# A change to a kernel

A Trainium2 kernel in Tile for eight cores. Each change is traced through the code before it is run; then its result is given, and at the end why.

## The inputs

From the reference program:

~~~python
kernel_name = 'mk_decoder_postln_d1_seqx_r4_041e54'
~~~

The reference program's inputs, by name, type and shape, before any split over the cores:

~~~text
x: bfloat16 [64, 128, 256]
ctx_1024: bfloat16 [64, 128, 256]
L0_attn_w_in: bfloat16 [768, 256]
L0_attn_w_out: bfloat16 [256, 256]
L0_xattn_Wq: bfloat16 [256, 256]
L0_xattn_bq: bfloat16 [256]
L0_xattn_Wk: bfloat16 [256, 256]
L0_xattn_bk: bfloat16 [256]
L0_xattn_Wv: bfloat16 [256, 256]
L0_xattn_bv: bfloat16 [256]
L0_xattn_Wo: bfloat16 [256, 256]
L0_xattn_bo: bfloat16 [256]
L0_ffn_Wr: bfloat16 [256, 8]
L0_ffn_br: bfloat16 [8]
L0_ffn_W1: bfloat16 [8, 256, 1024]
L0_ffn_b1: bfloat16 [8, 1024]
L0_ffn_W2: bfloat16 [8, 1024, 256]
L0_ffn_b2: bfloat16 [8, 256]
~~~

## The kernel

This version passes the check below. Lines that stand in the diff are not repeated here, as marked.

~~~python
import math
import concourse.bass as bass
from concourse import mybir
from concourse.masks import make_identity
BF = mybir.dt.bfloat16
F32 = mybir.dt.float32
I32 = mybir.dt.int32
U32 = mybir.dt.uint32
AF = mybir.ActivationFunctionType
ALU = mybir.AluOpType
AX = mybir.AxisListType
GRP = [list(range(8))]
CAP = 1229
NST = 10
ALL = ("core_a", "core_b", "hbm")
def input_shard_spec():
    return {
        "x": (ALL, None, None),
        "ctx_1024": (ALL, None, None),
        "L0_ffn_W1": (ALL, None, None),
        "L0_ffn_b1": (ALL, None),
# ... lines 22 to 27 stand in the diff
    V, S, T, G = nc.vector, nc.scalar, nc.tensor, nc.gpsimd
    import contextlib
    es = contextlib.ExitStack()
    with es:
        const = es.enter_context(tc.sbuf_pool(name="const", bufs=1))
        big = es.enter_context(tc.sbuf_pool(name="big", bufs=1))
        wk = es.enter_context(tc.sbuf_pool(name="wk", bufs=3))
# ... lines 35 to 72 stand in the diff
        V.tensor_copy(out=modd[:], in_=par_i[:])
        mev = const.tile([128, 1], F32, name="mev")
# ... lines 75 to 258 stand in the diff
        V.tensor_tensor(out=ex[:], in0=lg[:], in1=mx[:, :, 0:1].broadcast_to([128, 8, 8]), op=ALU.subtract)
        S.activation(out=ex[:], in_=ex[:], func=AF.Exp)
        sme = big.tile([128, 8], F32, name="sme")
        V.tensor_reduce(out=sme[:], in_=ex[:], axis=AX.X, op=ALU.add)
        V.reciprocal(out=sme[:], in_=sme[:])
        mif = big.tile([128, 8, 2], F32, name="mif")
        V.tensor_copy(out=mif[:], in_=mi[:, :, 0:2])
        o1 = big.tile([128, 8, 8], F32, name="o1")
        o2 = big.tile([128, 8, 8], F32, name="o2")
        iob = io8[:].unsqueeze(1).broadcast_to([128, 8, 8])
        V.tensor_tensor(out=o1[:], in0=iob, in1=mif[:, :, 0:1].broadcast_to([128, 8, 8]), op=ALU.is_equal)
        V.tensor_tensor(out=o2[:], in0=iob, in1=mif[:, :, 1:2].broadcast_to([128, 8, 8]), op=ALU.is_equal)
        V.tensor_tensor(out=o1[:], in0=o1[:], in1=o2[:], op=ALU.add)
        V.tensor_tensor(out=ex[:], in0=ex[:], in1=sme[:].unsqueeze(2).broadcast_to([128, 8, 8]), op=ALU.mult)
        V.tensor_tensor(out=ex[:], in0=ex[:], in1=o1[:], op=ALU.mult)
        gs = big.tile([128, 8, 8], F32, name="gs")
        V.scalar_tensor_tensor(out=gs[:].rearrange("p e j -> p j e"), in0=o1[:], scalar=-1.0, in1=ex[:], op0=ALU.add, op1=ALU.add)
        gv = big.tile([128, 8, 8], F32, name="gv")
        x2all = dram.tile([8192, 256], BF, name="x2all")
        with tc.collective(replica_groups=GRP, shared_outs=[gv[:], x2all[:]], sems=2) as cc:
            s1, s2 = cc.sems
            n1 = cc.remote_dma_broadcast_einops(gv[:], gs[:], remote_sem=s1, rearrange="R p S j -> S p R j")
            n2 = cc.remote_dma_broadcast_einops(x2all[:], x2b[:], remote_sem=s2, repeat="R p j d -> S (R j p) d")
# ... lines 282 to 288 stand in the diff
        G.iota(kio[:], pattern=[[1, TT]], base=0, channel_multiplier=0, allow_small_or_imprecise_dtypes=True)
        lo = sm.tile([128, 1], F32, name="lo")
        V.memset(lo[:], 0.0)
        hi = None
        for r in range(6):
            step = 2.0 ** (-4 * (r + 1))
            th = sm.tile([128, TT], F32, name="th")
            V.tensor_scalar(out=th[:], in0=kio[:], scalar1=step, scalar2=lo[:], op0=ALU.mult, op1=ALU.add)
            cmp = moe.tile([128, TT, 64], BF, name="cmp", bufs=2)
            V.tensor_tensor(out=cmp[:], in0=g64.unsqueeze(1).broadcast_to([128, TT, 64]), in1=th[:].unsqueeze(2).broadcast_to([128, TT, 64]), op=ALU.is_ge)
            cp = sm.tile([128, TT], F32, name="cp")
# ... lines 300 to 306 stand in the diff
            V.tensor_scalar(out=ge[:, 1:TT], in0=pc[:, 1:TT], scalar1=float(CAP), scalar2=None, op0=ALU.is_ge, op1=ALU.add, accum_out=nk[:])
            lo2 = sm.tile([128, 1], F32, name="lo")
            V.tensor_scalar(out=lo2[:], in0=nk[:], scalar1=step, scalar2=lo[:], op0=ALU.mult, op1=ALU.add)
            lo = lo2
        hi = sm.tile([128, 1], F32, name="hi")
        V.tensor_scalar(out=hi[:], in0=lo[:], scalar1=2.0 ** -24, scalar2=None, op0=ALU.add)
        sel = moe.tile([128, 2, 64], BF, name="sel")
        V.tensor_scalar(out=sel[:, 0, :], in0=g64, scalar1=hi[:], scalar2=None, op0=ALU.is_ge)
# ... lines 315 to 322 stand in the diff
        zz = const.tile([128, 128], F32, name="zz")
        V.memset(zz[:], 0.0)
        inc = moe.tile([128, 128], F32, name="inc")
        V.tensor_tensor_scan(out=inc[:], data0=pt2[:], data1=zz[:], initial=0.0, op0=ALU.add, op1=ALU.add)
        pos = moe.tile([128, 128], F32, name="pos")
        V.tensor_tensor(out=pos[:], in0=inc[:], in1=pt2[:], op=ALU.subtract)
        V.tensor_tensor(out=pos[:], in0=pos[:], in1=pt1[:], op=ALU.add)
        V.scalar_tensor_tensor(out=pos[:], in0=pos[:], scalar=-8192.0, in1=self_, op0=ALU.add, op1=ALU.mult)
        pq = moe.tile([128, 64], F32, name="pq")
        V.tensor_tensor(out=pq[:], in0=pos[:, 0:64], in1=pos[:, 64:128], op=ALU.add)
        V.tensor_scalar(out=pq[:], in0=pq[:], scalar1=8192.0, scalar2=None, op0=ALU.add)
        over = moe.tile([128, 64], F32, name="over")
        V.tensor_scalar(out=over[:], in0=pq[:], scalar1=float(CAP), scalar2=8192.0, op0=ALU.is_ge, op1=ALU.mult)
        pi = moe.tile([128, 64], I32, name="pi")
        V.tensor_tensor(out=pi[:], in0=pq[:], in1=over[:], op=ALU.add)
        ai = moe.tile([128, 64], I32, name="ai")
        V.tensor_scalar(out=ai[:], in0=pi[:], scalar1=7, scalar2=None, op0=ALU.logical_shift_right)
        bi = moe.tile([128, 64], I32, name="bi")
        V.tensor_scalar(out=bi[:], in0=pi[:], scalar1=127, scalar2=None, op0=ALU.bitwise_and)
        af = moe.tile([128, 64], BF, name="af")
        V.tensor_copy(out=af[:], in_=ai[:])
        bf_ = moe.tile([128, 64], BF, name="bf_")
        V.tensor_copy(out=bf_[:], in_=bi[:])
        ioa = const.tile([128, NST], BF, name="ioa")
        G.iota(ioa[:], pattern=[[1, NST]], base=0, channel_multiplier=0, allow_small_or_imprecise_dtypes=True)
        iob_ = const.tile([128, 128], BF, name="iob_")
        G.iota(iob_[:], pattern=[[1, 128]], base=0, channel_multiplier=0, allow_small_or_imprecise_dtypes=True)
        ioc = const.tile([128, 64], BF, name="ioc")
        G.iota(ioc[:], pattern=[[1, 64]], base=1, channel_multiplier=0, allow_small_or_imprecise_dtypes=True)
        ghi = moe.tile([128, 64], BF, name="ghi")
        V.tensor_copy(out=ghi[:], in_=g64)
        glo = moe.tile([128, 64], BF, name="glo")
        V.tensor_tensor(out=glo[:], in0=g64, in1=ghi[:], op=ALU.subtract)
        rh = moe.tile([128, 64, 4, NST], BF, name="rh")
        eqA = moe.tile([128, 64, NST], BF, name="eqA")
        V.tensor_tensor(out=eqA[:], in0=af[:].unsqueeze(2).broadcast_to([128, 64, NST]), in1=ioa[:].unsqueeze(1).broadcast_to([128, 64, NST]), op=ALU.is_equal)
# ... lines 359 to 365 stand in the diff
            for cc_ in range(16):
                col = q4 * 16 + cc_
                T.matmul(pl_[:], lhsT=ob[:, cc_, :], rhs=rh[:, col, :, :], start=(col == 0), stop=(col == 63))
        tl = moe.tile([128, 4, NST], F32, name="tl")
        V.tensor_copy(out=tl[:], in_=pl_[:])
        tok_f = moe.tile([128, NST], F32, name="tok_f")
        V.scalar_tensor_tensor(out=tok_f[:], in0=tl[:, 1, :], scalar=128.0, in1=tl[:, 0, :], op0=ALU.mult, op1=ALU.add)
        V.tensor_scalar(out=tok_f[:], in0=tok_f[:], scalar1=-128.0, scalar2=None, op0=ALU.add)
        gidx = moe.tile([128, NST], I32, name="gidx")
        V.tensor_scalar(out=gidx[:], in0=tok_f[:], scalar1=0.0, scalar2=None, op0=ALU.max)
        inval = moe.tile([128, NST], F32, name="inval")
        V.tensor_scalar(out=inval[:], in0=tok_f[:], scalar1=0.0, scalar2=100000.0, op0=ALU.is_lt, op1=ALU.mult)
        sidx = moe.tile([128, NST], I32, name="sidx")
        V.tensor_tensor(out=sidx[:], in0=tok_f[:], in1=inval[:], op=ALU.add)
        gate = moe.tile([128, NST], F32, name="gate")
        V.tensor_tensor(out=gate[:], in0=tl[:, 2, :], in1=tl[:, 3, :], op=ALU.add)
        xgT = moe.tile([128, 2, NST * 128], BF, name="xgT")
# ... lines 383 to 405 stand in the diff
            n1 = cc.remote_dma_broadcast_einops(ysum[:], yd[:], remote_sem=s1, reduce="R (S j p) d -> S p j d", op=ALU.add, sizes={"j": 8, "p": 128})
            cc.wait_inc(s1, n1, acquire=[ysum[:]], acquire_for_writing=[yd[:]])
        fin = moe.tile([128, 8, 256], BF, name="fin")
        every = moe.tile([128, 8, 8, 256], BF, name="every")
# ... lines 410 to 416 stand in the diff
                ns.append(cc.remote_dma_broadcast_einops(every[:, j], fin[:, j, :], remote_sem=cc.sems[j], repeat="R p d -> S p R d"))
            for j in range(8):
                cc.wait_inc(cc.sems[j], ns[j], acquire=[every[:, j]])
        for j in range(8):
            nc.sync.dma_start(out=out[:, :, :].rearrange("(r a) s d -> a s r d", a=8)[j], in_=every[:, j])
~~~

## The check

Each version is built for the chip and then run in the instruction-level simulator with its race detector on. The run must end, and the outputs must be finite and agree with the reference within bounds. A version can fail by a data race, a semaphore race, a deadlock, NaN or inf, wrong values, a read of memory that it has not written, or a refusal by the build. The simulator fills memory that was never written with NaN and refuses most reads of bytes that still belong to an earlier tile. Tile gives a tile its slot at its first write; tiles of one tag take their slots in the order in which the code first writes them, while other ready work may be reordered; a deadlock over slots is found when the kernel is built.

## Change 1, to the kernel above

~~~diff
--- before.py
+++ after.py
@@ -22,6 +22,75 @@
         "L0_ffn_W2": (ALL, None, None),
         "L0_ffn_b2": (ALL, None),
     }
+class Ops:
+    XLAT = 0.22
+    SLAT = {"P": 0.0, "A": 0.0, "D": 0.06, "G": 0.06}
+    def __init__(self, pool):
+        self.pool = pool
+        self.ops = {}
+        self.order = []
+    def add(self, name, eng, deps, fn, acq=None, uses=None, last=True, rel=0.0):
+        self.ops[name] = dict(name=name, eng=eng, deps=list(deps), fn=fn, acq=acq, uses=uses, last=last, rel=rel)
+        self.order.append(name)
+    def run(self):
+        ops, names = self.ops, self.order
+        idx = {n: k for k, n in enumerate(names)}
+        succ = {n: [] for n in names}
+        for n in names:
+            for d in ops[n]["deps"]:
+                succ[d].append(n)
+        prio = {}
+        def pr(n):
+            if n not in prio:
+                prio[n] = min(ops[n]["eng"].values()) + max([self.XLAT + pr(m) for m in succ[n]], default=0.0)
+            return prio[n]
+        for n in names:
+            pr(n)
+        free = {"A": 0.0, "D": 0.0, "P": 0.0, "G": 0.0}
+        res = {"b": {k: 0.0 for k in range(4)}, "s": {k: 0.0 for k in range(2)}}
+        held, done, bank_of, tiles = {}, {}, {}, {}
+        todo = set(names)
+        while todo:
+            best = None
+            for n in todo:
+                o = ops[n]
+                if any(d not in done for d in o["deps"]):
+                    continue
+                slot_t = 0.0
+                if o["acq"]:
+                    fr = res[o["acq"]]
+                    if not fr:
+                        continue
+                    slot = min(fr, key=lambda k: fr[k])
+                    slot_t = fr[slot]
+                for e, dur in o["eng"].items():
+                    t = max(free[e], o["rel"], slot_t)
+                    for d in o["deps"]:
+                        td, ed = done[d]
+                        t = max(t, td + (self.SLAT[e] if ed == e else self.XLAT))
+                    key = (round(t / 0.15), -prio[n], t + dur, idx[n])
+                    if best is None or key < best[0]:
+                        best = (key, n, e, t, dur)
+            _, n, e, t, dur = best
+            o = ops[n]
+            todo.discard(n)
+            arg = None
+            if o["acq"]:
+                fr = res[o["acq"]]
+                slot = min(fr, key=lambda k: fr[k])
+                del fr[slot]
+                bank_of[n] = (o["acq"], slot)
+                tag = o["acq"] + str(slot)
+                arg = lambda shape, dt, tag=tag: self.pool.tile(shape, dt, name="ps_" + tag, tag=tag, bufs=1)
+            elif o["uses"]:
+                arg = tiles[o["uses"]]
+            tiles[n] = o["fn"](e, arg)
+            free[e] = t + dur
+            done[n] = (t + dur, e)
+            if o["uses"] and o["last"]:
+                kind, slot = bank_of[o["uses"]]
+                res[kind][slot] = t + dur + self.XLAT
+        self.length = max(t for t, _ in done.values())
 def kernel(tc, ins, outs):
     nc = tc.nc
     out = outs[0]
@@ -35,38 +104,40 @@
         sm = es.enter_context(tc.sbuf_pool(name="sm", bufs=4))
         att_es = contextlib.ExitStack()
         att = att_es.enter_context(tc.sbuf_pool(name="att", bufs=1))
-        pss = es.enter_context(tc.psum_pool(name="pss", bufs=2))
-        psm = es.enter_context(tc.psum_pool(name="psm", bufs=4))
+        psa = att_es.enter_context(tc.psum_pool(name="psa", bufs=1))
         dram = es.enter_context(tc.tile_pool(name="dram", bufs=1, space=bass.MemoryType.DRAM))
         def load(name, shape, ap, eng=nc.sync, dt=BF, pool=const):
             t = pool.tile(shape, dt, name=name)
             eng.dma_start(out=t[:], in_=ap)
             return t
-        x_sb = load("x_sb", [128, 8, 256], ins["x"][:, :, :].rearrange("b s d -> s b d"))
-        win = load("win", [128, 6, 256], ins["L0_attn_w_in"][:, :].rearrange("(a p) e -> p a e", p=128), nc.scalar)
-        wout = load("wout", [128, 2, 256], ins["L0_attn_w_out"][:, :].rearrange("(a p) e -> p a e", p=128), nc.scalar)
+        x_sb = const.tile([128, 8, 256], BF, name="x_sb")
+        win = const.tile([128, 6, 256], BF, name="win")
+        win_d = ins["L0_attn_w_in"][:, :].rearrange("(a p) e -> p a e", p=128)
+        nc.sync.dma_start(out=x_sb[:, 0:4], in_=ins["x"][0:4, :, :].rearrange("b s d -> s b d"))
+        nc.scalar.dma_start(out=win[:, 0:4], in_=win_d[:, 0:4])
+        nc.sync.dma_start(out=win[:, 4:6], in_=win_d[:, 4:6])
+        nc.sync.dma_start(out=x_sb[:, 4:8], in_=ins["x"][4:8, :, :].rearrange("b s d -> s b d"))
+        wout = load("wout", [128, 2, 256], ins["L0_attn_w_out"][:, :].rearrange("(a p) e -> p a e", p=128))
         c_sb = load("c_sb", [128, 8, 256], ins["ctx_1024"][:, :, :].rearrange("b s d -> s b d"))
-        W = {}
-        for n in ("Wq", "Wk", "Wv", "Wo"):
-            W[n] = load(n, [128, 2, 256], ins["L0_xattn_" + n][:, :].rearrange("(a p) e -> p a e", p=128))
-        bcol = {}
-        for n in ("bq", "bk", "bv"):
-            bcol[n] = load(n, [128, 2], ins["L0_xattn_" + n][:].rearrange("(a p) -> p a", p=128))
-        bo_row = load("bo_row", [1, 256], ins["L0_xattn_bo"][:].unsqueeze(0))
-        wr = load("wr", [128, 2, 8], ins["L0_ffn_Wr"][:, :].rearrange("(a p) e -> p a e", p=128))
-        br_row = load("br_row", [1, 8], ins["L0_ffn_br"][:].unsqueeze(0))
-        w1 = load("w1", [128, 2, 1024], ins["L0_ffn_W1"][0].rearrange("(a p) h -> p a h", p=128))
-        w2 = load("w2", [128, 8, 256], ins["L0_ffn_W2"][0].rearrange("(a p) d -> p a d", p=128))
-        b1c = load("b1c", [128, 8], ins["L0_ffn_b1"][0].rearrange("(a p) -> p a", p=128))
-        b2_row = load("b2_row", [1, 256], ins["L0_ffn_b2"][:, :])
+        junk = const.tile([128, 512], BF, name="junk")
+        V.memset(junk[:], 0.0)
+        dk = const.tile([128, 128], F32, name="dk")
+        G.iota(dk[:], pattern=[[-1, 128]], base=0, channel_multiplier=1, allow_small_or_imprecise_dtypes=True)
+        pidx = const.tile([128, 1], I32, name="pidx")
+        G.iota(pidx[:], pattern=[[0, 1]], base=0, channel_multiplier=1)
+        five = const.tile([128, 1], F32, name="five")
+        V.memset(five[:], 5.0)
+        dkm = const.tile([128, 128], F32, name="dkm")
+        V.tensor_scalar(out=dkm[:], in0=dk[:], scalar1=0.0, scalar2=-100000.0, op0=ALU.is_gt, op1=ALU.mult)
+        V.tensor_tensor(out=dkm[:], in0=dkm[:], in1=dk[:], op=ALU.add)
+        E = const.tile([128, 4, 4, 128], BF, name="E")
+        for i in range(4):
+            for c in range(4):
+                h = (c // 2) * 8 + 2 * i + (c % 2)
+                sl = 2.0 ** (-0.5 * (h + 1))
+                S.activation(out=E[:, i, c, :], in_=dkm[:], func=AF.Exp, scale=sl, bias=five[:] if h == 0 else 0.0)
         ident = const.tile([128, 128], BF, name="ident")
         make_identity(nc, ident[:])
-        ones = const.tile([128, 128], BF, name="ones")
-        V.memset(ones[:], 1.0)
-        tri = const.tile([128, 128], BF, name="tri")
-        G.affine_select(out=tri[:], in_=ones[:], pattern=[[1, 128]], compare_op=ALU.is_gt, fill=0.0, base=0, channel_multiplier=-1)
-        pidx = const.tile([128, 1], I32, name="pidx")
-        G.iota(pidx[:], pattern=[[0, 1]], base=0, channel_multiplier=1)
         par_i = const.tile([128, 1], I32, name="par_i")
         V.tensor_scalar(out=par_i[:], in0=pidx[:], scalar1=4, scalar2=1, op0=ALU.logical_shift_right, op1=ALU.bitwise_and)
         modd = const.tile([128, 1], F32, name="modd")
@@ -75,184 +146,278 @@
         V.tensor_scalar(out=mev[:], in0=modd[:], scalar1=-1.0, scalar2=1.0, op0=ALU.mult, op1=ALU.add)
         pf = const.tile([128, 1], F32, name="pf")
         V.tensor_copy(out=pf[:], in_=pidx[:])
-        dki = const.tile([128, 128], I32, name="dki")
-        G.iota(dki[:], pattern=[[-1, 128]], base=0, channel_multiplier=1)
-        dk = const.tile([128, 128], F32, name="dk")
-        V.tensor_copy(out=dk[:], in_=dki[:])
-        dkm = const.tile([128, 128], F32, name="dkm")
-        V.tensor_scalar(out=dkm[:], in0=dk[:], scalar1=0.0, scalar2=None, op0=ALU.min)
         mhalf = const.tile([128, 1], F32, name="mhalf")
         V.memset(mhalf[:], -0.5)
-        five = const.tile([128, 1], F32, name="five")
-        V.memset(five[:], 5.0)
-        E = const.tile([128, 4, 4, 128], BF, name="E")
-        for i in range(4):
-            for c in range(4):
-                h = (c // 2) * 8 + 2 * i + (c % 2)
-                sl = 2.0 ** (-0.5 * (h + 1))
-                S.activation(out=E[:, i, c, :], in_=dkm[:], func=AF.Exp, scale=sl, bias=five[:] if h == 0 else 0.0)
-        G.affine_select(out=E[:].rearrange("p a b q -> p (a b) q"), in_=E[:].rearrange("p a b q -> p (a b) q"), pattern=[[0, 16], [1, 128]], compare_op=ALU.is_ge, fill=0.0, base=0, channel_multiplier=-1)
-        b32 = {}
-        for n in ("bq", "bk"):
-            b32[n] = const.tile([128, 2], F32, name=n + "f")
-            V.tensor_copy(out=b32[n][:], in_=bcol[n][:])
-        bqe = const.tile([128, 2], F32, name="bqe")
-        V.tensor_scalar(out=bqe[:], in0=b32["bq"][:], scalar1=mev[:], scalar2=None, op0=ALU.mult)
-        bqo = const.tile([128, 2], F32, name="bqo")
-        V.tensor_scalar(out=bqo[:], in0=b32["bq"][:], scalar1=modd[:], scalar2=None, op0=ALU.mult)
-        b1f = const.tile([128, 8], F32, name="b1f")
-        V.tensor_copy(out=b1f[:], in_=b1c[:])
+        ones = const.tile([128, 128], BF, name="ones")
+        V.memset(ones[:], 1.0)
+        bq_row = const.tile([128, 256], BF, name="bq_row")
+        brow = const.tile([128, 256], BF, name="brow")
+        b2_row = const.tile([128, 256], BF, name="b2_row")
+        br_row = const.tile([128, 8], BF, name="br_row")
+        va = att.tile([128, 8, 16, 17], BF, name="va")
+        va2 = att.tile([128, 8, 16, 17], BF, name="va2")
+        G.memset(va[:, :, :, 16], 1.0)
+        G.memset(va2[:, :, :, 16], 1.0)
+        for t_ in (bq_row, brow, b2_row, br_row):
+            G.memset(t_[:], 0.0)
+        tri = const.tile([128, 128], BF, name="tri")
+        G.affine_select(out=tri[:], in_=ones[:], pattern=[[1, 128]], compare_op=ALU.is_gt, fill=0.0, base=0, channel_multiplier=-1)
         zt = const.tile([128, 2048], BF, name="zt")
         G.memset(zt[:], 0.0)
+        W = {}
+        for n in ("Wk", "Wv", "Wq", "Wo"):
+            W[n] = load(n, [128, 2, 256], ins["L0_xattn_" + n][:, :].rearrange("(a p) e -> p a e", p=128))
+        bcol = {}
+        for n in ("bk", "bv"):
+            bcol[n] = load(n, [128, 2], ins["L0_xattn_" + n][:].rearrange("(a p) -> p a", p=128))
+        nc.sync.dma_start(out=bq_row[0:1, :], in_=ins["L0_xattn_bq"][:].unsqueeze(0))
+        bo_row = load("bo_row", [1, 256], ins["L0_xattn_bo"][:].unsqueeze(0))
+        wr = load("wr", [128, 2, 8], ins["L0_ffn_Wr"][:, :].rearrange("(a p) e -> p a e", p=128))
+        nc.sync.dma_start(out=br_row[0:1, :], in_=ins["L0_ffn_br"][:].unsqueeze(0))
+        w1 = load("w1", [128, 2, 1024], ins["L0_ffn_W1"][0].rearrange("(a p) h -> p a h", p=128))
+        w2 = load("w2", [128, 8, 256], ins["L0_ffn_W2"][0].rearrange("(a p) d -> p a d", p=128))
+        b1c = load("b1c", [128, 8], ins["L0_ffn_b1"][0].rearrange("(a p) -> p a", p=128))
+        nc.sync.dma_start(out=b2_row[0:1, :], in_=ins["L0_ffn_b2"][:, :])
+        bke = const.tile([128, 2], F32, name="bke")
+        bko = const.tile([128, 2], F32, name="bko")
+        b1f = const.tile([128, 8], F32, name="b1f")
         yd = dram.tile([8192, 256], BF, name="yd")
         for k in range(8):
             nc.sync.dma_start(out=yd[k * 1024:(k + 1) * 1024, :].rearrange("(p a) d -> p (a d)", p=128), in_=zt[:])
-        def transpose_blocks(dst, srcs, eng):
-            n = len(srcs)
-            pt = psm.tile([128, n, 128], BF, name="pt", tag="psm")
-            for a, s in enumerate(srcs):
-                T.transpose(pt[:, a, :], s, ident[:])
-            if eng is S:
-                S.copy(out=dst, in_=pt[:])
-            else:
-                V.tensor_copy(out=dst, in_=pt[:])
         winT = const.tile([128, 2, 768], BF, name="winT")
         woutT = const.tile([128, 2, 256], BF, name="woutT")
         xT = att.tile([128, 2, 1024], BF, name="xT")
         cT = att.tile([128, 2, 1024], BF, name="cT")
-        for et in range(2):
-            transpose_blocks(xT[:, et, :].rearrange("p (a b) -> p a b", b=128), [x_sb[:, b, et * 128:(et + 1) * 128] for b in range(8)], V)
-            transpose_blocks(winT[:, et, :].rearrange("p (a b) -> p a b", b=128), [win[:, a, et * 128:(et + 1) * 128] for a in range(6)], V)
-        for et in range(2):
-            transpose_blocks(woutT[:, et, :].rearrange("p (a b) -> p a b", b=128), [wout[:, a, et * 128:(et + 1) * 128] for a in range(2)], V)
-        pb = psm.tile([1, 256], F32, name="pb", tag="psm")
-        for a in range(2):
-            T.matmul(pb[:], lhsT=bcol["bv"][:, a:a + 1], rhs=W["Wo"][:, a, :], start=(a == 0), stop=(a == 1))
-        brow = const.tile([1, 256], BF, name="brow")
-        V.tensor_tensor(out=brow[:], in0=pb[:], in1=bo_row[:], op=ALU.add)
         qe = att.tile([128, 2, 1024], BF, name="qe")
         qo = att.tile([128, 2, 1024], BF, name="qo")
         kT = att.tile([128, 2, 1024], BF, name="kT")
-        va = att.tile([128, 8, 16, 17], BF, name="va")
-        qe2 = att.tile([128, 2, 1024], BF, name="qe2")
-        qo2 = att.tile([128, 2, 1024], BF, name="qo2")
-        kT2 = att.tile([128, 2, 1024], BF, name="kT2")
-        va2 = att.tile([128, 8, 16, 17], BF, name="va2")
-        G.memset(va[:], 1.0)
-        G.memset(va2[:], 1.0)
-        x1T = att.tile([128, 2, 1024], BF, name="x1T")
-        def proj_T(w_ap, rhsT, ft, lo, n):
-            ps = psm.tile([128, 512], F32, name="pp", tag="psm")
-            for et in range(2):
-                T.matmul(ps[:, :n], lhsT=w_ap(et, ft), rhs=rhsT[:, et, lo:lo + n], start=(et == 0), stop=(et == 1))
-            return ps
-        def proj_v(b, srcT, w_ap, va_):
-            ps = psm.tile([128, 256], F32, name="pv", tag="psm")
-            for et in range(2):
-                T.matmul(ps[:], lhsT=srcT[:, et, b * 128:(b + 1) * 128], rhs=w_ap(et), start=(et == 0), stop=(et == 1))
-            V.tensor_copy(out=va_[:, b, :, 0:16], in_=ps[:].rearrange("p (h d) -> p h d", d=16))
-        for nt in range(2):
-            sl = slice(nt * 512, nt * 512 + 512)
-            for ft in range(2):
-                ps = proj_T(lambda et, f: winT[:, et, f * 128:(f + 1) * 128], xT, ft, nt * 512, 512)
-                V.tensor_scalar(out=qe[:, ft, sl], in0=ps[:], scalar1=mev[:], scalar2=None, op0=ALU.mult)
-                V.tensor_scalar(out=qo[:, ft, sl], in0=ps[:], scalar1=modd[:], scalar2=None, op0=ALU.mult)
-                ps = proj_T(lambda et, f: winT[:, et, 256 + f * 128:256 + (f + 1) * 128], xT, ft, nt * 512, 512)
-                V.tensor_copy(out=kT[:, ft, sl], in_=ps[:])
-            for b in range(nt * 4, nt * 4 + 4):
-                proj_v(b, xT, lambda et: winT[:, et, 512:768], va)
-        def ctx_proj():
-            for et in range(2):
-                transpose_blocks(cT[:, et, :].rearrange("p (a b) -> p a b", b=128), [c_sb[:, b, et * 128:(et + 1) * 128] for b in range(8)], V)
-            for nt in range(2):
-                sl = slice(nt * 512, nt * 512 + 512)
-                for ft in range(2):
-                    ps = proj_T(lambda et, f: W["Wk"][:, et, f * 128:(f + 1) * 128], cT, ft, nt * 512, 512)
-                    V.tensor_scalar(out=kT2[:, ft, sl], in0=ps[:], scalar1=b32["bk"][:, ft:ft + 1], scalar2=None, op0=ALU.add)
-                for b in range(nt * 4, nt * 4 + 4):
-                    proj_v(b, cT, lambda et: W["Wv"][:, et, :], va2)
-        den = {1: big.tile([128, 8, 16], F32, name="den1"), 2: big.tile([128, 8, 16], F32, name="den2")}
+        q2 = att.tile([128, 2, 1024], BF, name="q2")
+        k2e = att.tile([128, 2, 1024], BF, name="k2e")
+        k2o = att.tile([128, 2, 1024], BF, name="k2o")
         x1b = att.tile([128, 8, 256], BF, name="x1b")
         x2b = big.tile([128, 8, 256], BF, name="x2b")
-        def layernorm(src, dst):
-            st = sm.tile([128, 6], F32, name="st")
-            V.bn_stats(out=st[:], in_=src)
-            mv = sm.tile([128, 2], F32, name="mv")
-            V.bn_aggr(out=mv[:], in_=st[:])
-            rs = sm.tile([128, 1], F32, name="rs")
-            G.tensor_scalar(out=rs[:], in0=mv[:, 1:2], scalar1=1e-5, scalar2=None, op0=ALU.add)
-            G.tensor_tensor(out=rs[:], in0=rs[:], in1=mhalf[:], op=ALU.pow)
-            V.tensor_scalar(out=dst, in0=src, scalar1=mv[:, 0:1], scalar2=rs[:], op0=ALU.subtract, op1=ALU.mult)
-        def attention(layer, b):
-            Q = (qe, qo) if layer == 1 else (qe2, qo2)
-            K = kT if layer == 1 else kT2
-            Va = va if layer == 1 else va2
-            tok = slice(b * 128, (b + 1) * 128)
-            P = att.tile([128, 4, 4, 128], BF, name="P", bufs=3)
-            for hf in range(2):
-                ps = pss.tile([128, 2, 4, 128], F32, name="ps")
-                for ii in range(2):
-                    i = hf * 2 + ii
-                    rows = slice(32 * i, 32 * i + 32)
-                    for c in range(4):
-                        ft, par = c // 2, c % 2
-                        T.matmul(ps[:, ii, c, :], lhsT=K[rows, ft, tok], rhs=Q[par][rows, ft, tok], start=True, stop=True)
-                S.activation(out=P[:, hf * 2:hf * 2 + 2], in_=ps[:], func=AF.Exp, scale=0.25 if layer == 1 else 1.0)
-            if layer == 1:
-                P2 = att.tile([128, 4, 4, 128], BF, name="P2", bufs=2)
-                V.tensor_tensor(out=P2[:], in0=P[:], in1=E[:], op=ALU.mult)
-            else:
-                P2 = P
-            po = psm.tile([128, 16, 17], F32, name="po", tag="psm")
-            for h in range(16):
-                c = (h // 8) * 2 + h % 2
-                i = (h // 2) % 4
-                T.matmul(po[:, h, :], lhsT=P2[:, i, c, :], rhs=Va[:, b, h, :], start=True, stop=True)
-            V.tensor_copy(out=den[layer][:, b, :], in_=po[:, :, 16])
-            rc = sm.tile([128, 16], F32, name="rc")
-            V.reciprocal(out=rc[:], in_=po[:, :, 16])
-            cx = wk.tile([128, 16, 16], BF, name="cx")
-            V.tensor_tensor(out=cx[:], in0=po[:, :, 0:16], in1=rc[:].unsqueeze(2).broadcast_to([128, 16, 16]), op=ALU.mult)
-            cxT = wk.tile([128, 2, 128], BF, name="cxT")
-            cxf = cx[:].rearrange("p h d -> p (h d)")
-            transpose_blocks(cxT[:], [cxf[:, 0:128], cxf[:, 128:256]], V)
-            pr = psm.tile([128, 256], F32, name="pr", tag="psm")
-            wo = woutT if layer == 1 else W["Wo"]
-            res = x_sb if layer == 1 else x1b
-            T.matmul(pr[:], lhsT=ident[:], rhs=res[:, b, :], start=True, stop=False)
-            if layer == 2:
-                T.matmul(pr[:], lhsT=ones[0:1, :], rhs=brow[:], start=False, stop=False)
-            for et in range(2):
-                T.matmul(pr[:], lhsT=cxT[:, et, :], rhs=wo[:, et, :], start=False, stop=(et == 1))
-            if layer == 1:
-                layernorm(pr[:], x1b[:, b, :])
-                transpose_blocks(x1T[:, :, tok], [x1b[:, b, 0:128], x1b[:, b, 128:256]], V)
-                for ft in range(2):
-                    ps = proj_T(lambda et, f: W["Wq"][:, et, f * 128:(f + 1) * 128], x1T, ft, b * 128, 128)
-                    V.tensor_scalar(out=qe2[:, ft, tok], in0=ps[:, :128], scalar1=mev[:], scalar2=bqe[:, ft:ft + 1], op0=ALU.mult, op1=ALU.add)
-                    V.tensor_scalar(out=qo2[:, ft, tok], in0=ps[:, :128], scalar1=modd[:], scalar2=bqo[:, ft:ft + 1], op0=ALU.mult, op1=ALU.add)
-            else:
-                layernorm(pr[:], x2b[:, b, :])
+        rcp = {1: big.tile([128, 8, 16], F32, name="rcp1"), 2: big.tile([128, 8, 16], F32, name="rcp2")}
         lg = big.tile([128, 8, 8], F32, name="lg")
         mx = big.tile([128, 8, 8], F32, name="mx")
         mi = big.tile([128, 8, 8], U32, name="mi")
-        def router(b):
-            x2T = wk.tile([128, 2, 128], BF, name="x2T")
-            transpose_blocks(x2T[:], [x2b[:, b, 0:128], x2b[:, b, 128:256]], V)
-            pl = psm.tile([128, 8], F32, name="pl", tag="psm")
-            T.matmul(pl[:], lhsT=ones[0:1, :], rhs=br_row[:], start=True, stop=False)
+        wq_ap = lambda et, f: winT[:, et, f * 128:(f + 1) * 128]
+        wk_ap = lambda et, f: winT[:, et, 256 + f * 128:256 + (f + 1) * 128]
+        wv_ap = lambda et: winT[:, et, 512:768]
+        wk2_ap = lambda et, f: W["Wk"][:, et, f * 128:(f + 1) * 128]
+        wv2_ap = lambda et: W["Wv"][:, et, :]
+        ops = Ops(psa)
+        add = ops.add
+        EV = {"A": 0.05, "D": 0.07}
+        def evac(name, ps_op, cols, f, deps=(), engs="AD", bf=False, last=True):
+            d = {"A": 0.06 + cols * 0.00083, "D": 0.07 + cols * (0.00052 if bf else 0.00103)}
+            add(name, {e: d[e] for e in engs}, [ps_op] + list(deps), f, uses=ps_op, last=last)
+        def cpy(e, dst, s_):
+            (S.copy if e == "A" else V.tensor_copy)(out=dst, in_=s_)
+        def scl(e, dst, s_, m):
+            if e == "A":
+                S.activation(out=dst, in_=s_, func=AF.Copy, scale=m)
+            else:
+                V.tensor_scalar(out=dst, in0=s_, scalar1=m, scalar2=None, op0=ALU.mult)
+        def trans(name, srcs, deps, dst, rel=0.0):
+            n = len(srcs)
+            def f(e, bank):
+                t = bank([128, n, 128], BF)
+                for k_, s_ in enumerate(srcs):
+                    T.transpose(t[:, k_, :], s_(), ident[:])
+                return t
+            add(name + ".p", {"P": 0.08 * n}, deps, f, acq="b", rel=rel)
+            evac(name, name + ".p", n * 128, lambda e, t: cpy(e, dst(), t[:].rearrange("p a q -> p (a q)")), bf=True)
+        def proj(name, hf, ft, w_ap, srcT, deps):
+            def f(e, bank):
+                t = bank([128, 512], F32)
+                for et in range(2):
+                    T.matmul(t[:], lhsT=w_ap(et, ft), rhs=srcT[:, et, hf * 512:hf * 512 + 512], start=(et == 0), stop=(et == 1))
+                return t
+            add(name, {"P": 0.5}, deps, f, acq="b")
+        def projv(name, b0, w_ap, srcT, va_, deps):
+            def f(e, bank):
+                t = bank([128, 2, 256], F32)
+                for bb in range(2):
+                    for et in range(2):
+                        T.matmul(t[:, bb, :], lhsT=srcT[:, et, (b0 + bb) * 128:(b0 + bb + 1) * 128], rhs=w_ap(et), start=(et == 0), stop=(et == 1))
+                return t
+            add(name + ".p", {"P": 0.5}, deps, f, acq="b")
+            evac(name, name + ".p", 512, lambda e, t: cpy(e, va_[:, b0:b0 + 2, :, 0:16], t[:].rearrange("p b (h d) -> p b h d", d=16)))
+        for hf in range(2):
             for et in range(2):
-                T.matmul(pl[:], lhsT=x2T[:, et, :], rhs=wr[:, et, :], start=False, stop=(et == 1))
-            V.tensor_copy(out=lg[:, b, :], in_=pl[:])
-            V.max(out=mx[:, b, :], in_=lg[:, b, :])
-            V.max_index(out=mi[:, b, :], in_max=mx[:, b, :], in_values=lg[:, b, :])
-        for b in range(8):
-            attention(1, b)
-            if b == 0:
-                ctx_proj()
-        for b in range(8):
-            attention(2, b)
-            router(b)
+                trans(f"xT{hf}{et}", [lambda a=a, hf=hf, et=et: x_sb[:, hf * 4 + a, et * 128:(et + 1) * 128] for a in range(4)], [],
+                      lambda hf=hf, et=et: xT[:, et, hf * 512:hf * 512 + 512], rel=(4.2, 6.5)[hf])
+                trans(f"cT{hf}{et}", [lambda a=a, hf=hf, et=et: c_sb[:, hf * 4 + a, et * 128:(et + 1) * 128] for a in range(4)], [],
+                      lambda hf=hf, et=et: cT[:, et, hf * 512:hf * 512 + 512], rel=9.0)
+        for part in range(3):
+            blk = (2, 0, 4)[part]
+            trans(f"winT{part}", [lambda a=a, et=et, blk=blk: win[:, blk + a, et * 128:(et + 1) * 128] for et in range(2) for a in range(2)], [],
+                  lambda blk=blk: winT[:, :, blk * 128:blk * 128 + 256], rel=(4.0, 4.0, 6.0)[part])
+        trans("woutT", [lambda a=a, e_=e_: wout[:, a, e_ * 128:(e_ + 1) * 128] for e_ in range(2) for a in range(2)], [],
+              lambda: woutT[:].rearrange("p e f -> p (e f)"), rel=8.0)
+        for hf in range(2):
+            sl = slice(hf * 512, hf * 512 + 512)
+            xd = [f"xT{hf}0", f"xT{hf}1"]
+            for ft in range(2):
+                proj(f"k{hf}{ft}.p", hf, ft, wk_ap, xT, xd + ["winT0"])
+                evac(f"k{hf}{ft}", f"k{hf}{ft}.p", 512, lambda e, t, ft=ft, sl=sl: cpy(e, kT[:, ft, sl], t[:]))
+                proj(f"q{hf}{ft}.p", hf, ft, wq_ap, xT, xd + ["winT1"])
+                evac(f"qe{hf}{ft}", f"q{hf}{ft}.p", 512, lambda e, t, ft=ft, sl=sl: scl(e, qe[:, ft, sl], t[:], mev[:]), last=False)
+                evac(f"qo{hf}{ft}", f"q{hf}{ft}.p", 512, lambda e, t, ft=ft, sl=sl: scl(e, qo[:, ft, sl], t[:], modd[:]), deps=[f"qe{hf}{ft}"])
+            for b0 in (0, 2):
+                projv(f"va{hf * 4 + b0}", hf * 4 + b0, wv_ap, xT, va, xd + ["winT2"])
+        def fbk(e, _):
+            V.tensor_scalar(out=bke[:], in0=bcol["bk"][:], scalar1=mev[:], scalar2=None, op0=ALU.mult)
+            V.tensor_scalar(out=bko[:], in0=bcol["bk"][:], scalar1=modd[:], scalar2=None, op0=ALU.mult)
+        add("bk", {"D": 0.2}, [], fbk, rel=14.0)
+        def kbias(e, dst, s_, m, bias):
+            if e == "A":
+                S.activation(out=dst, in_=s_, func=AF.Identity, scale=m, bias=bias)
+            else:
+                V.tensor_scalar(out=dst, in0=s_, scalar1=m, scalar2=bias, op0=ALU.mult, op1=ALU.add)
+        for hf in range(2):
+            sl = slice(hf * 512, hf * 512 + 512)
+            xd = [f"cT{hf}0", f"cT{hf}1"]
+            for ft in range(2):
+                proj(f"k2{hf}{ft}.p", hf, ft, wk2_ap, cT, xd)
+                evac(f"k2e{hf}{ft}", f"k2{hf}{ft}.p", 512, lambda e, t, ft=ft, sl=sl: kbias(e, k2e[:, ft, sl], t[:], mev[:], bke[:, ft:ft + 1]), deps=["bk"], last=False)
+                evac(f"k2o{hf}{ft}", f"k2{hf}{ft}.p", 512, lambda e, t, ft=ft, sl=sl: kbias(e, k2o[:, ft, sl], t[:], modd[:], bko[:, ft:ft + 1]), deps=[f"k2e{hf}{ft}"])
+            for b0 in (0, 2):
+                projv(f"vb{hf * 4 + b0}", hf * 4 + b0, wv2_ap, cT, va2, xd)
+        def fbrow_p(e, bank):
+            t = bank([128, 256], F32)
+            for a_ in range(2):
+                T.matmul(t[0:1, :], lhsT=bcol["bv"][:, a_:a_ + 1], rhs=W["Wo"][:, a_, :], start=(a_ == 0), stop=(a_ == 1))
+            return t
+        add("brow.p", {"P": 0.25}, [], fbrow_p, acq="b", rel=16.0)
+        add("brow", {"D": 0.34}, ["brow.p"], lambda e, t: V.tensor_tensor(out=brow[0:1, :], in0=t[0:1, :], in1=bo_row[:], op=ALU.add), uses="brow.p")
+        add("b1", {"D": 0.1}, ["brow"], lambda e, _: V.tensor_copy(out=b1f[:], in_=b1c[:]), rel=20.0)
+        st = {}
+        for u in range(16):
+            layer, b = u // 8 + 1, u % 8
+            tok = slice(b * 128, (b + 1) * 128)
+            st[u] = {}
+            hs = b // 4
+            def fS(e, bank, u=u, hf=0, layer=layer, tok=tok):
+                t = bank([128, 2, 4, 128], F32)
+                for c in range(4):
+                    for ii in range(2):
+                        i = 2 * hf + ii
+                        rows = slice(32 * i, 32 * i + 32)
+                        ft, par = c // 2, c % 2
+                        if layer == 1:
+                            l_, r_ = kT[rows, ft, tok], (qe, qo)[par][rows, ft, tok]
+                        else:
+                            l_, r_ = (k2e, k2o)[par][rows, ft, tok], q2[rows, ft, tok]
+                        T.matmul(t[:, ii, c, :], lhsT=l_, rhs=r_, start=True, stop=True)
+                return t
+            def fexp(e, t, u=u, hf=0, layer=layer):
+                if hf == 0:
+                    st[u]["P"] = att.tile([128, 4, 4, 128], BF, name="P", bufs=4)
+                S.activation(out=st[u]["P"][:, hf * 2:hf * 2 + 2], in_=t[:], func=AF.Exp, scale=0.25 if layer == 1 else 1.0)
+            def fem(e, _, u=u, hf=0):
+                if hf == 0:
+                    st[u]["P2"] = att.tile([128, 4, 4, 128], BF, name="P2", bufs=3)
+                s_ = slice(hf * 2, hf * 2 + 2)
+                V.tensor_tensor(out=st[u]["P2"][:, s_], in0=st[u]["P"][:, s_], in1=E[:, s_], op=ALU.mult)
+            for hf in range(2):
+                if layer == 1:
+                    sd = [f"k{hs}0", f"k{hs}1", f"qo{hs}0", f"qo{hs}1"]
+                else:
+                    sd = [f"k2o{hs}0", f"k2o{hs}1", f"q2.{b}"]
+                if u + hf > 0:
+                    sd.append(f"S{u}.0" if hf else f"S{u - 1}.1")
+                add(f"S{u}.{hf}", {"P": 0.5}, sd, lambda e, bank, hf=hf, f=fS: f(e, bank, hf=hf), acq="s")
+                xd_ = [f"S{u}.{hf}"]
+                if u + hf > 0:
+                    xd_.append(f"X{u}.0" if hf else f"X{u - 1}.1")
+                if hf == 0 and u >= 4:
+                    xd_ += [f"C{u - 4}"]
+                add(f"X{u}.{hf}", {"A": 0.904}, xd_, lambda e, t, hf=hf, f=fexp: f(e, t, hf=hf), uses=f"S{u}.{hf}")
+                if layer == 1:
+                    add(f"M{u}.{hf}", {"D": 0.61}, [f"X{u}.{hf}"] + ([f"M{u}.0"] if hf else [f"C{u - 3}"] if u >= 3 else []), lambda e, _, hf=hf, f=fem: f(e, _, hf=hf))
+            pd = [(f"M{u}." if layer == 1 else f"X{u}.") + str(hf) for hf in range(2)]
+            def fC(e, bank, u=u, b=b, layer=layer):
+                t = bank([128, 16, 17], F32)
+                P_ = st[u]["P2" if layer == 1 else "P"]
+                for i in range(4):
+                    for c in range(4):
+                        h = (c // 2) * 8 + 2 * i + (c % 2)
+                        T.matmul(t[:, h, :], lhsT=P_[:, i, c, :], rhs=(va if layer == 1 else va2)[:, b, h, :], start=True, stop=True)
+                return t
+            add(f"C{u}", {"P": 0.45}, pd + [("va" if layer == 1 else "vb") + str(b // 2 * 2)] + ([f"T{u - 4}.p", f"E{u - 4}"] if u >= 4 else []), fC, acq="b")
+            def fnorm(e, t, u=u, b=b, layer=layer):
+                rc = rcp[layer]
+                V.reciprocal(out=rc[:, b, :], in_=t[:, :, 16])
+                st[u]["cx"] = wk.tile([128, 16, 16], BF, name="cx", bufs=4)
+                V.tensor_tensor(out=st[u]["cx"][:], in0=t[:, :, 0:16], in1=rc[:, b, :].unsqueeze(2).broadcast_to([128, 16, 16]), op=ALU.mult)
+            add(f"N{u}", {"D": 0.63}, [f"C{u}"], fnorm, uses=f"C{u}")
+            def cxa(a, u=u):
+                return st[u]["cx"][:].rearrange("p h d -> p (h d)")[:, a * 128:(a + 1) * 128]
+            def cxd(u=u):
+                st[u]["cxT"] = wk.tile([128, 2, 128], BF, name="cxT", bufs=4)
+                return st[u]["cxT"][:].rearrange("p a q -> p (a q)")
+            trans(f"T{u}", [lambda f=cxa: f(0), lambda f=cxa: f(1)], [f"N{u}"], cxd)
+            def fE(e, bank, u=u, b=b, layer=layer):
+                t = bank([128, 256], F32)
+                T.matmul(t[:], lhsT=ident[:], rhs=(x_sb if layer == 1 else x1b)[:, b, :], start=True, stop=False)
+                if layer == 2:
+                    T.matmul(t[:], lhsT=ones[:], rhs=brow[:], start=False, stop=False)
+                for et in range(2):
+                    T.matmul(t[:], lhsT=st[u]["cxT"][:, et, :], rhs=(woutT if layer == 1 else W["Wo"])[:, et, :], start=False, stop=(et == 1))
+                return t
+            add(f"E{u}", {"P": 0.45}, [f"T{u}", "woutT" if layer == 1 else "brow"] + ([f"F{u - 4}"] if u >= 4 else []), fE, acq="b")
+            def fst(e, t, u=u):
+                s_ = sm.tile([128, 6], F32, name="st")
+                V.bn_stats(out=s_[:], in_=t[:])
+                mv = sm.tile([128, 2], F32, name="mv")
+                V.bn_aggr(out=mv[:], in_=s_[:])
+                st[u]["mv"] = mv
+            add(f"L{u}", {"D": 0.53}, [f"E{u}"], fst, uses=f"E{u}", last=False)
+            def frs(e, _, u=u):
+                rs = sm.tile([128, 1], F32, name="rs")
+                G.tensor_scalar(out=rs[:], in0=st[u]["mv"][:, 1:2], scalar1=1e-5, scalar2=None, op0=ALU.add)
+                G.tensor_tensor(out=rs[:], in0=rs[:], in1=mhalf[:], op=ALU.pow)
+                st[u]["rs"] = rs
+            add(f"R{u}", {"G": 0.8}, [f"L{u}"], frs)
+            def fln(e, t, u=u, b=b, layer=layer):
+                V.tensor_scalar(out=(x1b if layer == 1 else x2b)[:, b, :], in0=t[:], scalar1=st[u]["mv"][:, 0:1], scalar2=st[u]["rs"][:], op0=ALU.subtract, op1=ALU.mult)
+            add(f"Y{u}", {"D": 0.46}, [f"R{u}", f"E{u}"], fln, uses=f"E{u}")
+            def xna(a, b=b, layer=layer):
+                return (x1b if layer == 1 else x2b)[:, b, a * 128:(a + 1) * 128]
+            def xnd(u=u):
+                st[u]["xnT"] = wk.tile([128, 2, 128], BF, name="xnT", bufs=4)
+                return st[u]["xnT"][:].rearrange("p a q -> p (a q)")
+            trans(f"U{u}", [lambda f=xna: f(0), lambda f=xna: f(1)], [f"Y{u}"], xnd)
+            def fF(e, bank, u=u, layer=layer):
+                xnT = st[u]["xnT"]
+                t = bank([128, 256], F32)
+                if layer == 1:
+                    for ft in range(2):
+                        fs = slice(ft * 128, (ft + 1) * 128)
+                        T.matmul(t[:, fs], lhsT=bq_row[:, fs], rhs=ones[:], start=True, stop=False)
+                        for et in range(2):
+                            T.matmul(t[:, fs], lhsT=W["Wq"][:, et, fs], rhs=xnT[:, et, :], start=False, stop=(et == 1))
+                else:
+                    T.matmul(t[:, 0:8], lhsT=ones[:], rhs=br_row[:], start=True, stop=False)
+                    for et in range(2):
+                        T.matmul(t[:, 0:8], lhsT=xnT[:, et, :], rhs=wr[:, et, :], start=False, stop=(et == 1))
+                return t
+            add(f"F{u}", {"P": 0.4 if layer == 1 else 0.1}, [f"U{u}"], fF, acq="b")
+            if layer == 1:
+                evac(f"q2.{b}", f"F{u}", 256, lambda e, t, tok=tok: cpy(e, q2[:, :, tok], t[:].rearrange("p (f t) -> p f t", f=2)))
+            else:
+                def flg(e, t, b=b):
+                    V.tensor_copy(out=lg[:, b, :], in_=t[:, 0:8])
+                    V.max(out=mx[:, b, :], in_=lg[:, b, :])
+                    V.max_index(out=mi[:, b, :], in_max=mx[:, b, :], in_values=lg[:, b, :])
+                add(f"Z{u}", {"D": 0.5}, [f"F{u}"], flg, uses=f"F{u}")
+        pw = psa.tile([128, 512], F32, name="pw", tag="b3", bufs=1)
+        ET = mybir.EngineType
+        with tc.manual_schedule(engines={ET.PE, ET.Activation, ET.DVE}):
+            for _ in range(8):
+                T.matmul(pw[:], lhsT=junk[:, 0:128], rhs=junk[:], start=True, stop=True)
+            ops.run()
         io8 = const.tile([128, 8], F32, name="io8")
         G.iota(io8[:], pattern=[[1, 8]], base=0, channel_multiplier=0, allow_small_or_imprecise_dtypes=True)
         ex = big.tile([128, 8, 8], F32, name="ex")
@@ -282,7 +447,14 @@
             cc.wait_inc(s1, n1, acquire=[gv[:]])
             cc.wait_inc(s2, n2, acquire=[x2all[:]])
         att_es.close()
+        pss = es.enter_context(tc.psum_pool(name="pss", bufs=2, reuse_waits="tile"))
         moe = es.enter_context(tc.sbuf_pool(name="moe", bufs=1, reuse_waits="tile"))
+        psm = es.enter_context(tc.psum_pool(name="psm", bufs=1, reuse_waits="tile"))
+        def tr2(srcs):
+            pt = psm.tile([128, 2, 128], BF, name="pt2", tag="mt", bufs=2)
+            for a, s_ in enumerate(srcs):
+                T.transpose(pt[:, a, :], s_, ident[:])
+            return pt
         g64 = gv[:].rearrange("p r j -> p (r j)")
         TT = 16
         kio = const.tile([128, TT], F32, name="kio")
@@ -300,7 +472,7 @@
             V.tensor_reduce(out=cp[:], in_=cmp[:], axis=AX.X, op=ALU.add)
             cpb = sm.tile([128, TT], BF, name="cpb")
             V.tensor_copy(out=cpb[:], in_=cp[:])
-            pc = psm.tile([128, TT], F32, name="pc", tag="psm")
+            pc = psm.tile([128, TT], F32, name="pc", tag="mt", bufs=2)
             T.matmul(pc[:], lhsT=ones[:], rhs=cpb[:], start=True, stop=True)
             ge = sm.tile([128, TT], F32, name="ge")
             nk = sm.tile([128, 1], F32, name="nk")
@@ -315,8 +487,8 @@
         selge = moe.tile([128, 64], BF, name="selge")
         V.tensor_scalar(out=selge[:], in0=g64, scalar1=lo[:], scalar2=None, op0=ALU.is_ge)
         V.tensor_tensor(out=sel[:, 1, :], in0=selge[:], in1=sel[:, 0, :], op=ALU.subtract)
-        pt1 = psm.tile([128, 128], F32, name="pt1", tag="psm")
-        pt2 = psm.tile([128, 128], F32, name="pt2", tag="psm")
+        pt1 = psm.tile([128, 128], F32, name="pt1", tag="mt", bufs=2)
+        pt2 = psm.tile([128, 128], F32, name="pt2", tag="mt", bufs=2)
         self_ = sel[:].rearrange("p a c -> p (a c)")
         T.matmul(pt1[:], lhsT=tri[:], rhs=self_, start=True, stop=True)
         T.matmul(pt2[:], lhsT=ones[:], rhs=self_, start=True, stop=True)
@@ -359,7 +531,7 @@
         V.tensor_scalar(out=rh[:, :, 0, :], in0=eqA[:], scalar1=pf[:], scalar2=None, op0=ALU.mult)
         for v, src in ((1, ioc), (2, ghi), (3, glo)):
             V.tensor_tensor(out=rh[:, :, v, :], in0=eqA[:], in1=src[:].unsqueeze(2).broadcast_to([128, 64, NST]), op=ALU.mult)
-        pl_ = psm.tile([128, 4, NST], F32, name="pl_", tag="psm")
+        pl_ = psm.tile([128, 4, NST], F32, name="pl_", tag="mt", bufs=2)
         for q4 in range(4):
             ob = moe.tile([128, 16, 128], BF, name="ob", bufs=2)
             V.tensor_tensor(out=ob[:], in0=bf_[:, q4 * 16:q4 * 16 + 16].unsqueeze(2).broadcast_to([128, 16, 128]), in1=iob_[:].unsqueeze(1).broadcast_to([128, 16, 128]), op=ALU.is_equal)
@@ -383,23 +555,34 @@
         for s in range(NST):
             xg = wk.tile([128, 256], BF, name="xg")
             G.indirect_dma_start(out=xg[:], out_offset=None, in_=x2all[:], in_offset=bass.IndirectOffsetOnAxis(ap=gidx[:, s:s + 1], axis=0), oob_is_err=False)
-            transpose_blocks(xgT[:, :, s * 128:(s + 1) * 128], [xg[:, 0:128], xg[:, 128:256]], V)
+            V.tensor_copy(out=xgT[:, :, s * 128:(s + 1) * 128], in_=tr2([xg[:, 0:128], xg[:, 128:256]])[:])
         hT = moe.tile([128, 8, NST * 128], BF, name="hT")
         for lo_s, n in ((0, 4), (4, 4), (8, 2)):
             c0, cn = lo_s * 128, n * 128
             for m in range(8):
-                ph = psm.tile([128, 512], F32, name="ph", tag="psm")
+                ph = pss.tile([128, 512], F32, name="ph", tag="ps", bufs=2)
                 for et in range(2):
                     T.matmul(ph[:, :cn], lhsT=w1[:, et, m * 128:(m + 1) * 128], rhs=xgT[:, et, c0:c0 + cn], start=(et == 0), stop=(et == 1))
                 S.activation(out=hT[:, m, c0:c0 + cn], in_=ph[:, :cn], func=AF.Silu, bias=b1f[:, m:m + 1])
             for s in range(lo_s, lo_s + n):
-                py = psm.tile([128, 256], F32, name="py", tag="psm")
-                T.matmul(py[:], lhsT=ones[0:1, :], rhs=b2_row[:], start=True, stop=False)
+                py = psm.tile([128, 256], F32, name="py", tag="mt", bufs=2)
+                T.matmul(py[:], lhsT=ones[:], rhs=b2_row[:], start=True, stop=False)
                 for m in range(8):
                     T.matmul(py[:], lhsT=hT[:, m, s * 128:(s + 1) * 128], rhs=w2[:, m, :], start=False, stop=(m == 7))
                 yo = wk.tile([128, 256], BF, name="yo")
                 V.tensor_scalar(out=yo[:], in0=py[:], scalar1=gate[:, s:s + 1], scalar2=None, op0=ALU.mult)
                 G.indirect_dma_start(out=yd[:], out_offset=bass.IndirectOffsetOnAxis(ap=sidx[:, s:s + 1], axis=0), in_=yo[:], in_offset=None, bounds_check=8191, oob_is_err=False)
+        def layernorm_a(pr):
+            st = sm.tile([128, 6], F32, name="st")
+            V.bn_stats(out=st[:], in_=pr)
+            mv = sm.tile([128, 2], F32, name="mv")
+            V.bn_aggr(out=mv[:], in_=st[:])
+            rs = sm.tile([128, 1], F32, name="rs")
+            G.tensor_scalar(out=rs[:], in0=mv[:, 1:2], scalar1=1e-5, scalar2=None, op0=ALU.add)
+            G.tensor_tensor(out=rs[:], in0=rs[:], in1=mhalf[:], op=ALU.pow)
+            return mv, rs
+        def layernorm_b(src, dst, mv, rs):
+            V.tensor_scalar(out=dst, in0=src, scalar1=mv[:, 0:1], scalar2=rs[:], op0=ALU.subtract, op1=ALU.mult)
         ysum = moe.tile([128, 8, 256], BF, name="ysum")
         with tc.collective(replica_groups=GRP, shared_outs=[ysum[:]], shared_ins=[yd[:]], sems=1) as cc:
             (s1,) = cc.sems
@@ -410,7 +593,7 @@
         for j in range(8):
             z = wk.tile([128, 256], F32, name="z")
             V.tensor_tensor(out=z[:], in0=ysum[:, j, :], in1=x2b[:, j, :], op=ALU.add)
-            layernorm(z[:], fin[:, j, :])
+            layernorm_b(z[:], fin[:, j, :], *layernorm_a(z[:]))
         with tc.collective(replica_groups=GRP, shared_outs=[every[:, j] for j in range(8)], sems=8) as cc:
             ns = []
             for j in range(8):
~~~

### Trace

1. Hunks in order.
   - A new class `Ops` is a list scheduler over engines P/A/D/G, with slots `b` 0..3 and `s` 0..1.
   - Pools `pss`/`psm` give way to `psa` inside `att_es`, and `x_sb` and `win` load in halves.
   - `E` is built from a new `dkm` with no affine_select. Bias rows become 128-partition tiles, zeroed and then loaded into row 0.
   - Attention and router are rewritten as ops, run under `tc.manual_schedule` on PE, Activation and DVE after eight junk matmuls into `pw`, tag `b3`.
   - After `att_es.close()`, `pss` and `psm` are reopened, and tag `mt` (bufs=2) serves `pc`, `pt1`, `pt2`, `pl_`, `py` and `tr2`.
   - `layernorm` is split in two for the tail.

2. PSUM space. An `s` tile `[128, 2, 4, 128]` F32 is 4096 B, two banks, so two tags take 4. A `b` tile is at most `[128, 512]` F32 = 2048 B, so four tags take 4. `pw` shares `b3`. That totals exactly 8 banks. Afterwards `ps` takes 2 and `mt` takes 2, opened after `psa` closes. Space is enough.

3. SBUF space. `att` loses one 4096 B tile (`x1T`), gains one `P` (4096) and one `P2` (4096), so it grows by 4 KiB. `const` gains `junk` (1024 B) and small rows. The printed tiles stay far below the usable 208 KiB.

4. Row tiles writing one bank. In `fS` the loop is c outer, ii inner, with K = 32 rows at 32·i. Could two row tiles write one bank together? `t[:, ii, c, :]` has an ii stride of 4·128·4 = 2048 B, so i = 0 goes to bank 0 of the tile and i = 1 to bank 1. hf = 1 takes rows 64 and 96, in the other slot or after the exp has read this one. Each bank gets one row tile.

5. Can the list scheduler run dry, leaving `best` None at the unpack?
   - Each `b` holder is freed by ops that need no bank: `.p` by its evac, `q*.p` by qe then qo, `k2*.p` by k2e (dep `bk`, itself free of deps) then k2o, `C` by `N`, `E` by L, R, Y, and `F` by q2 or Z.
   - An `s` holder waits for `X{u}`, which at u >= 4 waits for `C{u-4}`. That needs a `b` bank, and those always drain.
   - All deps point to earlier ops, for example `S8.0` to `q2.0` to `F0`. Names match: `vb0`, `vb2`, `vb4`, `vb6` are created by `projv(f"vb{hf * 4 + b0}")`. No stall.

6. Slots in the fixed order, where it is enough that a tile's release is emitted before its successor's first write.
   - `P` bufs=4: X4.0 lists `C0`, and C0 follows M0.0 and M0.1, the readers of P of unit 0. At u = 12, C8 is itself the reader. Closed by `xd_ += [f"C{u - 4}"]`.
   - `P2` bufs=3: M3.0 lists `C0`, M7.0 lists `C4`.
   - `cx` bufs=4: N4 follows C4, which lists `T0.p`.
   - `cxT`: T4 follows C4, which lists `E0`.
   - `xnT`: U4 follows E4, which lists `F0`.
   - `mv` and `rs` (bufs=4): L4 follows E4, F0, U0, Y0. Unit 15 follows Y11 the same way.
   - PSUM: a slot returns to `res` only when its last user is emitted. `pw` ends before `ops.run()` begins.
   Every release precedes the matching acquisition, so the build finds no cycle.

7. Late closures. `arg` binds `tag=tag`. `fS`, `fexp` and `fem` receive hf through a lambda that also binds `f=`. Evac lambdas bind ft and sl. `cxa`, `cxd`, `xna` and `xnd` bind u or b. `st[u]["P"]` is made in X.0, and X.1 depends on it. `st` inside `layernorm_a` is local. No stale variable is found.

8. Mask. dk = p − q. For dk ≤ 0, dkm = dk, as before. For dk > 0 it is dk − 100000. The smallest slope, at h = 15, is 2^-8, giving about −390, and exp is 0 there. For h = 0 bias 5 leaves it 0. `E` equals the old triangular table, with no NaN.

9. Bias rows. `bq_row[:, fs]` as lhsT with `ones` gives out[m, n] = the sum over k of row k, and only row 0 is nonzero. `G.memset(t_[:], 0.0)` covers the other 127 rows and the DMA overwrites row 0. `brow[0:1, :]` is written by VectorE from `t[0:1, :]`, and E of layer 2 depends on `brow`. `br_row` and `b2_row` follow suit. All bytes are written.

10. Layer 2 mask moved to k. k2e = mev·ps + mev·bk, times unmasked q2 including bq. In a 32-row group only the chosen 16 rows contribute, the same sum as the old masked q. `(k2e, k2o)[par]` matches the old `Q[par]`.

11. Accumulation bits. `fF` in layer 1 runs two groups in one bank, fs 0:128 then 128:256. The second `start=True` clears bits after the first group has ended, so no later add loses its partial sum. `projv` and `fC` are sequential too.

12. First writes of `va`. `G.memset(va[:, :, :, 16], 1.0)` writes column 16 and the evacs write 0:16 for b0 and b0+1. C{b} reads 17 columns after `va{b//2*2}`. Complete.

13. Two readers of one bank. qe may run on ScalarE and qo on VectorE, and the Trainium skill's PSUM page makes even two reads of one bank × quadrant collide. qo lists qe, but that only orders emission. Both read one tile, and Tile serializes a same-bank pair on two engines within a tensor. This closes as well.

14. Operand forms. `winT` evac: `dst()` is `winT[:, :, blk * 128:blk * 128 + 256]`, shape [128, 2, 256], while the source is `t[:].rearrange("p a q -> p (a q)")`, shape [128, 512]. Would the build refuse it? Both hold 512 elements per partition in the same order: block k = et·2 + a lands at column blk·128 + a·128 of et. So the values are right. Whether the builder demands equal dims is not printed, and the Trainium skill does not say. `woutT` is flattened to match, which hints at care. This stays open.

15. ScalarE forms. `AF.Copy` with `scale=mev[:]` and `AF.Identity` with scale and bias as [128,1] fp32 pointers agree with the ACTIVATE operands in the Trainium skill's ScalarE page. R on GpSimd reads only the SBUF tiles `mv`, `rs` and `mhalf`.

16. Tail. `pt1` and `pt2` are both live with mt bufs=2, and `pl_` comes after their last readers `inc` and `pos`. `py` follows all `tr2` tiles, each freed by its copy. `ph` uses `ps`, two banks. `mi`, `lg` and `x2b` are filled for b = 0..7 by Z and Y of units 8..15. No deadlock or unwritten read is found.

17. Weighing. Ordering, slots, banks, mask and bias algebra all close. The riskiest new access is the rotation of `P` and `P2`, closed by the added `C{u - 4}` and `C{u - 3}` deps. The one open place is the unequal dims of the `winT` copy, a possible refusal by the build. The forecast is a pass, with H as the main alternative.

Verdict before the run: it passes the check (chance of passing: 77 in 100).

### Result

The version passed the check.

## Why change 1 passed

A near version deadlocked:

~~~text
concourse.bass_interp.DeadlockException: Deadlock detected!
Tile P_1035 (needed by I-1036, InstActivation from kernel.py::317) is waiting for a slot of tag 'P' (without tag= or offset=, a tile's tag is its name) of pool 'att' (bufs=4); all of that tag's slots are held by P_710, P_795, P_883, P_971.
Tile ps_s0_1072 (needed by I-1073, InstMatmult from kernel.py::312) is waiting for a slot of tag 's0' of pool 'psa' (bufs=1); all of that tag's slots are held by ps_s0_1016.
If the tiles on a line above must be live at the same time, raise bufs= for their tag or give some of them another tag.
[cut]
~~~

From that version to this one:

~~~diff
--- before.py
+++ after.py
@@ -332,7 +332,9 @@
                 if u + hf > 0:
                     xd_.append(f"X{u}.0" if hf else f"X{u - 1}.1")
+                if hf == 0 and u >= 4:
+                    xd_ += [f"C{u - 4}"]
                 add(f"X{u}.{hf}", {"A": 0.904}, xd_, lambda e, t, hf=hf, f=fexp: f(e, t, hf=hf), uses=f"S{u}.{hf}")
                 if layer == 1:
-                    add(f"M{u}.{hf}", {"D": 0.61}, [f"X{u}.{hf}"] + ([f"M{u}.0"] if hf else []), lambda e, _, hf=hf, f=fem: f(e, _, hf=hf))
+                    add(f"M{u}.{hf}", {"D": 0.61}, [f"X{u}.{hf}"] + ([f"M{u}.0"] if hf else [f"C{u - 3}"] if u >= 3 else []), lambda e, _, hf=hf, f=fem: f(e, _, hf=hf))
             pd = [(f"M{u}." if layer == 1 else f"X{u}.") + str(hf) for hf in range(2)]
             def fC(e, bank, u=u, b=b, layer=layer):
@@ -344,5 +346,5 @@
                         T.matmul(t[:, h, :], lhsT=P_[:, i, c, :], rhs=(va if layer == 1 else va2)[:, b, h, :], start=True, stop=True)
                 return t
-            add(f"C{u}", {"P": 0.45}, pd + [("va" if layer == 1 else "vb") + str(b // 2 * 2)], fC, acq="b")
+            add(f"C{u}", {"P": 0.45}, pd + [("va" if layer == 1 else "vb") + str(b // 2 * 2)] + ([f"T{u - 4}.p", f"E{u - 4}"] if u >= 4 else []), fC, acq="b")
             def fnorm(e, t, u=u, b=b, layer=layer):
                 rc = rcp[layer]
@@ -365,5 +367,5 @@
                     T.matmul(t[:], lhsT=st[u]["cxT"][:, et, :], rhs=(woutT if layer == 1 else W["Wo"])[:, et, :], start=False, stop=(et == 1))
                 return t
-            add(f"E{u}", {"P": 0.45}, [f"T{u}", "woutT" if layer == 1 else "brow"], fE, acq="b")
+            add(f"E{u}", {"P": 0.45}, [f"T{u}", "woutT" if layer == 1 else "brow"] + ([f"F{u - 4}"] if u >= 4 else []), fE, acq="b")
             def fst(e, t, u=u):
                 s_ = sm.tile([128, 6], F32, name="st")
~~~

`Ops.run` models the PSUM slots `b` and `s`, but not the SBUF tags. For PE, Activation and DVE, its emission order is the order inside `tc.manual_schedule`. A first write emitted before the release of the slot it needs can therefore close a cycle. This rule comes from the code and the slot rule in the check.

`P` has `bufs=4`, and here `xd_ += [f"C{u - 4}"]` keeps its rotation safe. Unit u's first exp is emitted only after `C{u - 4}`. That in turn depends on both `M` readers in layer 1, or is itself the reader in layer 2.

The near version lacks this dependency. Its message shows `P_1035`, needed by the exp I-1036, waiting while `P_710`, `P_795`, `P_883` and `P_971` hold all four slots. It also shows the PE matmul I-1073 waiting for `s0`, held by `ps_s0_1016`. Likely that tile awaits the blocked exp, and the op that would free a `P` slot sits, directly or through DVE, behind that matmul on PE. The message is cut, so that last link is likely only.

`[f"C{u - 3}"]` does the same job for `P2` with `bufs=3`. The additions to `C` and `E` cover `cx`, `cxT` and `xnT`. The printed part of the message names none of these four tags.

The trace in hindsight. Step 6 decided it: it matched each rotating tag to a dependency, except `st` of pool `sm`, whose only reader sits in the same op as its write, and the near version's run confirms the `P` entry. Step 5's drain argument concerns only `res`, which holds no SBUF tag, so step 6 was needed.

Step 1 is loose: "Bias rows become 128-partition tiles, zeroed and then loaded into row 0". `bo_row` stays `[1, 256]`, and row 0 of `brow` is computed by VectorE; step 9 has the latter right. Step 1 also says that `x_sb` and `win` load in halves; only `x_sb` does, while `win` loads as four blocks and then two.

Recounts hold: 2·2 + 4·1 = 8 banks; `att` grows by −4096 + 2·4096 = 4096 B; −100000/256 ≈ −390.6.

Step 14 left the `[128, 2, 256]` against `[128, 512]` copy open and called the flattened `woutT` a hint, which was a guess. The result settles that the builder accepts it and that the values agree. Nothing here was run on a chip.

To carry over. When a hand-written scheduler fixes the emission order of several engines, check for every rotating SBUF tag that the first write of tile u depends on the last reader of tile u − bufs, since the scheduler may model only its PSUM slots.
